# A change to a kernel

A Trainium2 kernel in raw Bass. Each change is traced through the code before it is run; then its result is given, and at the end why.

## The inputs

The reference program's inputs, by name, type and shape:

~~~text
L0_attn_x: float32 [1, 2048, 128]
L0_attn_W_disp: float32 [128, 256]
L0_attn_W_val: float32 [128, 128]
L0_attn_rel_pos_emb: float32 [64, 16]
L0_attn_W_strain: float32 [16, 16]
L0_attn_W_pos: float32 [16, 16]
L0_attn_W_bond: float32 [16, 1]
L0_attn_W_dmg: float32 [16, 16]
L0_attn_b_dmg: float32 [16]
L0_attn_W_dmg_out: float32 [16, 1]
L0_attn_b_dmg_out: float32 [1]
L0_attn_W_cproj: float32 [128, 128]
L0_ffn_m1: float32 [128, 64]
L0_ffn_m2: float32 [64, 8, 64]
L0_ffn_mb: float32 [8, 64]
L0_ffn_w1: float32 [128, 8, 64]
L0_ffn_w2: float32 [64, 8, 128]
L0_ffn_b2: float32 [128]
L1_attn_in_proj_w: float32 [512, 128]
L1_attn_out_proj_w: float32 [128, 256]
L1_attn_conv_w_f: float32 [256, 4]
L1_attn_conv_b_f: float32 [256]
L1_attn_x_proj_w_f: float32 [40, 256]
L1_attn_dt_proj_w_f: float32 [256, 8]
L1_attn_dt_proj_b_f: float32 [256]
L1_attn_A_log_f: float32 [256, 16]
L1_attn_D_f: float32 [256]
L1_attn_conv_w_r: float32 [256, 4]
L1_attn_conv_b_r: float32 [256]
L1_attn_x_proj_w_r: float32 [40, 256]
L1_attn_dt_proj_w_r: float32 [256, 8]
L1_attn_dt_proj_b_r: float32 [256]
L1_attn_A_log_r: float32 [256, 16]
L1_attn_D_r: float32 [256]
L1_ffn_Wg: float32 [128, 128]
L1_ffn_bg: float32 [128]
L1_ffn_We: float32 [8, 128, 128]
L1_ffn_be: float32 [8, 128]
L2_attn_in_proj_w: float32 [384, 128]
L2_attn_in_proj_b: float32 [384]
L2_attn_out_proj_w: float32 [128, 128]
L2_attn_out_proj_b: float32 [128]
L2_attn_Qp_w: float32 [64, 128]
L2_attn_Qp_b: float32 [64]
L2_attn_Kp_w: float32 [64, 128]
L2_attn_Kp_b: float32 [64]
L2_attn_Vp_w: float32 [128, 128]
L2_attn_Vp_b: float32 [128]
L2_attn_lam: float32 []
L2_attn_ff1_w: float32 [512, 128]
L2_attn_ff1_b: float32 [512]
L2_attn_ff2_w: float32 [128, 512]
L2_attn_ff2_b: float32 [128]
L2_attn_ln1_g: float32 [128]
L2_attn_ln1_b: float32 [128]
L2_attn_ln2_g: float32 [128]
L2_attn_ln2_b: float32 [128]
L2_ffn_w1_w: float32 [512, 128]
L2_ffn_w1_s: float32 [512]
L2_ffn_w2_w: float32 [512, 128]
L2_ffn_w2_s: float32 [512]
L2_ffn_h1_w: float32 [512, 512]
L2_ffn_h1_s: float32 [512]
L2_ffn_h2_w: float32 [512, 512]
L2_ffn_h2_s: float32 [512]
L2_ffn_w3_w: float32 [128, 512]
L2_ffn_w3_s: float32 [128]
L3_attn_w_qkv: float32 [384, 128]
L3_attn_w_o: float32 [128, 128]
L3_ffn_w_gate: int32 [384, 128]
L3_ffn_w_up: int32 [384, 128]
L3_ffn_w_down: int32 [128, 384]
~~~

## The kernel

This version passes the check below. Parts that the changes do not touch are left out, as marked.

~~~python
from contextlib import ExitStack
import concourse.bass as bass
from concourse import mybir
P = 128
T = 2048
TB = T // P
C = 128
CH = 512
NCH = T // CH
F32 = mybir.dt.float32
BF16 = mybir.dt.bfloat16
I32 = mybir.dt.int32
# ... lines 13 to 18 left out
        self.eng, self.sem, self.n, self.base = eng, sem, 0, 0
# ... lines 20 to 23 left out
    def enter(self, i, per, first=0):
# ... lines 25 to 29 left out
class Room:
    def __init__(self, nc, ctx, tag):
        self.nc, self.ctx, self.tag = nc, ctx, tag
    def sb(self, name, shape, dt=F32):
        return self.ctx.enter_context(self.nc.sbuf_tensor(f"{self.tag}_{name}", shape, dt))
    def sem(self, name):
        return self.ctx.enter_context(self.nc.semaphore(f"{self.tag}_{name}"))
# ... lines 37 to 42 left out
    g.ident = r.sb("ident", [P, P])
    g.ones = r.sb("ones", [P, P])
    g.eps = r.sb("eps", [P, 1])
    g.ps = ctx.enter_context(nc.psum_tensor("ps", [P, 8 * CH], F32))
# ... lines 47 to 62 left out
def layernorm_transpose(nc, g, tag, load=None, src=None, affine=None, natural=None, transposed=True):
    src = g.X if src is None else src
    with ExitStack() as ctx:
# ... lines 66 to 73 left out
        steps, var_ready, std_ready = r.sem("steps"), r.sem("var_ready"), r.sem("std_ready")
# ... lines 75 to 78 left out
        with nc.Block() as block:
# ... lines 80 to 85 left out
            def _(dve):
# ... lines 87 to 103 left out
                for b in range(0, TB, 2):
                    ins = dve.tensor_scalar(xn[:, b, :], src[:, b, :], mv[:, b, 0:1], rs[:, b:b + 1], ALU.subtract, ALU.mult)
# ... lines 106 to 132 left out
def bond_attention(nc, g, I):
    NH, HS, BD, W = 16, 8, 16, 64
# ... lines 135 to 142 left out
    ND, NP_, NBT = 5, 3, 4
    D_AT = (3, 4, 5, 6, 7)
    RING = (4, 5, 6)
    VB = 7
    with ExitStack() as ctx:
        r = Room(nc, ctx, "l0a")
        A = r.sb("A", [P, 2, 2, PAD + T])
# ... lines 150 to 152 left out
        wv = r.sb("wv", [C, C])
# ... lines 154 to 162 left out
        with ExitStack() as ctx2:
# ... lines 164 to 171 left out
            wo = r2.sb("wo", [P, 2])
# ... lines 173 to 254 left out
        dd = r.sb("diff_dve", [P, ND, 4, CH])
# ... lines 256 to 258 left out
        E = r.sb("exps", [P, 4, W, HH])
# ... lines 260 to 262 left out
        O = r.sb("o", [P, 4, C])
        OT = r.sb("oT", [C, CH])
# ... lines 265 to 270 left out
        maxd, expd = r.sem("max_done"), r.sem("exp_done")
# ... lines 272 to 281 left out
        def slot(s):
# ... lines 283 to 289 left out
        def window(s):
            p, q, hf, dg, k, n = place(s)
            first = A[:, hf, k, q * CH + 16 * dg + n + 1:q * CH + 16 * dg + n + 2]
            return bass.AP(first.tensor, first.offset, [list(first.ap[0]), [4, 4], [1, CH]])
        with nc.Block() as block:
# ... lines 295 to 391 left out
            def _(dve):
# ... lines 393 to 396 left out
                def values_copy(q, shifted):
                    u = use("v", q, shifted)
                    dve.wait_ge(filled, u + 1)
                    src = bank(RING[u % len(RING)]).rearrange("p (b h e) -> p b h e", b=4, e=HS)
# ... lines 401 to 491 left out
                for s in range(NT):
# ... lines 493 to 503 left out
                    src = window(s)
                    if k == 0:
                        dve.tensor_tensor(out, src, bank(0).unsqueeze(1).broadcast_to([P, 4, CH]), ALU.subtract).then_inc(diff_dve, 1)
                    else:
                        for c in range(4):
                            d = 16 * dg + 4 * c + n
                            ins = dve.scalar_tensor_tensor(out[:, c, :], src[:, c, :], pos[:, d:d + 1], bank(1), ALU.add, ALU.subtract)
# ... lines 511 to 569 left out
def masked_ffn(nc, g, I):
# ... lines 571 to 573 left out
    with ExitStack() as ctx:
# ... lines 575 to 597 left out
        lr_ps, lr_sb, const, steps = r.sem("lr_in_psum"), r.sem("lr_copied"), r.sem("const_ready"), r.sem("steps")
        lgt, up, hot, tied, act_ready = r.sem("logits_in_psum"), r.sem("mid_in_psum"), r.sem("equal_found"), r.sem("priority_ready"), r.sem("mid_masked")
        tr, mt, yps, xad, eqd = r.sem("mid_transposed"), r.sem("midT_copied"), r.sem("y_in_psum"), r.sem("x_added"), r.sem("logits_read")
        xb = r.sem("x_biased")
        with nc.Block() as block:
# ... lines 603 to 614 left out
            def _(pe):
# ... lines 616 to 628 left out
                def back(b):
# ... lines 630 to 664 left out
            def _(dve):
# ... lines 666 to 668 left out
                def mask(b):
# ... lines 670 to 674 left out
                    ins = dve.tensor_tensor(grp(eq[:, b % 2, :]), lg, mx[:, b % 2, :].unsqueeze(2).broadcast_to([P, D1, D2]), ALU.is_equal)
# ... lines 676 to 688 left out
                def finish(b):
                    dve.wait_ge(yps, b + 1)
                    dve.tensor_tensor(g.X[:, b, :], g.X[:, b, :], g.ps[:, (6 + b % 2) * CH:(6 + b % 2) * CH + C], ALU.add).then_inc(xad, 1)
# ... lines 692 to 700 left out
def mamba(nc, g, I):
    DI, NS, KW, R = 256, 16, 4, 8
    HV = DI // P
# ... lines 704 to 706 left out
    with ExitStack() as ctx:
# ... lines 708 to 741 left out
        with ExitStack() as ctx1:
# ... lines 743 to 749 left out
            ed, ud, ld_, steps, asteps, dtd = r1.sem("exp_done"), r1.sem("u_done"), r1.sem("ln_done"), r1.sem("steps"), r1.sem("act_steps"), r1.sem("dt_done")
            aready, stored = r1.sem("a_exp"), r1.sem("bc_stored")
            with nc.Block() as block:
# ... lines 753 to 815 left out
                def _(dve):
# ... lines 817 to 821 left out
                    for n in range(2 * HV):
# ... lines 823 to 826 left out
                        for k in range(1, KW):
                            ins = dve.scalar_tensor_tensor(xc[:, i, h, :], xi[:, h, at[k]:at[k] + T], cw[:, i, h, k:k + 1], xc[:, i, h, :],
# ... lines 829 to 852 left out
        with ExitStack() as ctx2:
# ... lines 854 to 870 left out
            with nc.Block() as block:
# ... lines 872 to 912 left out
                def _(dve):
                    step = Steps(dve, s1)
                    def scan(m):
                        gr, i, half, n, h = place(m)
                        view = slice(None, None, -1) if i else slice(None)
                        first = 0.0 if gr % 2 == 0 else state[:, i, n * HV + h:n * HV + h + 1]
# ... lines 919 to 954 left out
        with ExitStack() as ctx3:
            r3 = Room(nc, ctx3, "l1o")
            sz = r3.sb("sz", [P, HV, T])
            zps, szd, gd, yps, xad = r3.sem("z_in_psum"), r3.sem("silu_done"), r3.sem("gated"), r3.sem("y_in_psum"), r3.sem("x_added")
# ... lines 959 to 990 left out
def gated_experts(nc, g, I):
    E = 8
    with ExitStack() as ctx:
# ... lines 994 to 997 left out
        be = r.sb("be", [E, C])
# ... lines 999 to 1017 left out
        const, steps, lps, sub, expd, hot = r.sem("const_ready"), r.sem("steps"), r.sem("logits_in_psum"), r.sem("max_subtracted"), r.sem("exp_done"), r.sem("expert_known")
        otr, ocp, zps, zrd, bps, bcp = r.sem("onehot_transposed"), r.sem("onehot_copied"), r.sem("z_in_psum"), r.sem("z_read"), r.sem("bias_in_psum"), r.sem("bias_copied")
        xad, yd, probd, psteps = r.sem("x_added"), r.sem("chosen_done"), r.sem("prob_ready"), r.sem("pool_steps")
        with nc.Block() as block:
            @block.gpsimd
            def _(pool):
# ... lines 1024 to 1026 left out
                for b in range(TB):
# ... lines 1028 to 1031 left out
                    pool.tensor_tensor(g.X[:, b, :], g.X[:, b, :], acc[:, b % 2, :], ALU.add).then_inc(xad, 1)
            @block.tensor
            def _(pe):
# ... lines 1035 to 1041 left out
                mm.then_inc(otr, 1)
# ... lines 1043 to 1054 left out
            def _(act):
                act.wait_ge(sub, 1)
                act.activation(ex[:, :, :], lg[:, :, :], ACT.Exp).then_inc(expd, 1)
                act.wait_ge(otr, 1)
                act.copy(ohT[:, :, :].rearrange("e b t -> e (b t)"), g.ps[0:E, T:2 * T]).then_inc(ocp, 1)
                for b in range(TB):
                    act.wait_ge(bps, b + 1)
                    if b >= 2:
                        act.wait_ge(xad, b - 1)
                    act.copy(acc[:, b % 2, :], g.ps[:, (4 + b % 2) * CH:(4 + b % 2) * CH + C]).then_inc(bcp, 1)
            @block.vector
            def _(dve):
                step = Steps(dve, steps)
                for q in range(NCH):
                    dve.wait_ge(lps, q + 1)
                    last = dve.tensor_tensor(lg[:, 4 * q:4 * q + 4, :], g.ps[:, q * CH:(q + 1) * CH].rearrange("p (b c) -> p b c", c=C),
                                             bg[:, :].unsqueeze(1).broadcast_to([P, 4, C]), ALU.add)
                step(last)
                bc = lambda v: v.unsqueeze(2).broadcast_to([P, TB, C])
# ... lines 1074 to 1077 left out
                step(dve.tensor_tensor(eq[:, :, :], eq[:, :, :], pri[:, :].unsqueeze(1).broadcast_to([P, TB, C]), ALU.mult))
# ... lines 1079 to 1081 left out
                dve.wait_ge(expd, 1)
                step(dve.tensor_reduce(pr[:, :], ex[:, :, :], AX, ALU.add))
                step(dve.reciprocal(pr[:, :], pr[:, :]))
                dve.sem_inc(probd, 1)
                for b in range(TB):
                    o = (b % 2) * 2 * CH
                    dve.wait_ge(zps, b + 1)
                    dve.tensor_tensor(z[:, b % 2, :, :], g.ps[:, o:o + 2 * CH].rearrange("p (e f) -> p e f", e=E),
                                      oh[:, b, :].unsqueeze(2).broadcast_to([P, E, C]), ALU.mult).then_inc(zrd, 1)
                    dve.wait_ge(zrd, b + 1)
# ... lines 1092 to 1098 stand in the diff
    KR = PR + 3
    G4 = NH // 4
    QC = 1024
    with ExitStack() as ctx:
        r = Room(nc, ctx, tag)
        Qs = r.sb("Qs", [KR, 2, 4, T], BF16)
        Ks = r.sb("Ks", [KR, 2, 4, T], BF16)
        stacked = [r.sem("stacked0"), r.sem("stacked1")]
# ... lines 1107 to 1112 stand in the diff
        over = rg.sb("over", [1, 1], I32)
        mp = rg.sb("guard_parts", [NH, 3, T], BF16)
        mparts = nc.dram_tensor(f"{tag}_mparts", [3, NH, T], BF16, kind="Internal").ap()
        def split_guard(dve, step, split):
            for p_ in range(3):
                step(dve.tensor_copy(mp[:, p_, :], mT[:, :]))
                if p_ < 2:
                    step(dve.tensor_tensor(mT[:, :], mT[:, :], mp[:, p_, :], ALU.subtract))
            dve.sem_inc(split, 1)
# ... lines 1122 to 1126 left out
        def stack(sp, i, hg, slot, sem):
            heads = slice(hg * 4 * HS, (hg + 1) * 4 * HS)
            for a in range(3):
                for b in range(3):
                    rows = slice((3 * a + b) * HS, (3 * a + b + 1) * HS)
                    dst, part = ((Qs, a), (Ks, b))[i]
                    sp.dma_start(dst[rows, slot, :, :], parts[i, part, heads, :].rearrange("(h e) t -> e h t", e=HS)).then_inc(sem, 16)
        def stack_guard(sp, hg, slot, sem):
            sp.dma_start(Qs[PR:KR, slot, :, :], mparts[:, hg * 4:hg * 4 + 4, :]).then_inc(sem, 16)
        with ExitStack() as ctx1:
            r1 = Room(nc, ctx1, tag + "p")
# ... lines 1138 to 1144 stand in the diff
            qps, qcp, steps, split, stored = r1.sem("qk_in_psum"), r1.sem("qk_copied"), r1.sem("steps"), r1.sem("split"), [r1.sem("parts_stored0"), r1.sem("parts_stored1")]
            vps, vcp, onesd, ones_in = r1.sem("v_in_psum"), r1.sem("v_copied"), r1.sem("ones_ready"), r1.sem("ones_stacked")
            squared, selr, nps, kmd, und, ups = r1.sem("squared"), r1.sem("head_rows"), r1.sem("norms_in_psum"), r1.sem("kmax_done"), r1.sem("guard_done"), r1.sem("guards_in_row")
            gsplit, gstored = r1.sem("guard_split"), r1.sem("guard_stored")
            with nc.Block() as block:
                @block.gpsimd
                def _(pool):
                    pool.memset(sel[:, :], 1.0).then_inc(selr, 1)
                    pool.wait_ge(selr, 1)
                    pool.affine_select(out=sel[:, :], in_=sel[:, :], compare_op=ALU.is_ge, fill=0.0, base=0, pattern=[[-HS, NH]],
                                       channel_multiplier=1).then_inc(selr, 1)
                    pool.wait_ge(selr, 2)
                    pool.affine_select(out=sel[:, :], in_=sel[:, :], compare_op=ALU.is_ge, fill=0.0, base=HS - 1, pattern=[[HS, NH]],
                                       channel_multiplier=-1).then_inc(selr, 1)
                @block.tensor
                def _(pe):
                    for i in range(2):
                        for q in range(NCH):
                            mm = pe.matmul(g.ps[:, i * T + q * CH:i * T + (q + 1) * CH], wqkv[:, i, :], g.hT[:, q * CH:(q + 1) * CH],
# ... lines 1164 to 1166 left out
                    for i in (1, 2):
# ... lines 1168 to 1170 left out
                        for q in range(NCH):
                            mm = pe.matmul(g.ps[0:NH, T + q * CH:T + (q + 1) * CH], sel[:, :], sq[:, q * CH:(q + 1) * CH], start=True, stop=True)
# ... lines 1173 to 1177 left out
                    pe.matmul(g.ps[0:1, T:T + NH], kmax[:, 1:2], g.ident[0:NH, 0:NH], start=True, stop=True).then_inc(ups, 1)
                @block.scalar
                def _(act):
                    for i, s in enumerate((q_scale, k_scale)):
                        act.wait_ge(qps, i + 1)
                        b = 0.0 if bias is None else bias[i]
                        act.activation(f32[:, i, :], g.ps[:, i * T:(i + 1) * T], ACT.Identity, bias=b, scale=s).then_inc(qcp, 1)
                    for n, (i, s) in enumerate(((1, k_scale), (0, q_scale))):
# ... lines 1186 to 1188 left out
                        act.activation(sq[:, :], g.ps[:, i * T:(i + 1) * T], ACT.Square, bias=b, scale=s).then_inc(squared, 1)
                    act.wait_ge(nps, 2)
                    act.activation(mT[:, :], g.ps[0:NH, T:2 * T], ACT.Sqrt, scale=kmax[:, 0:1]).then_inc(und, 1)
                @block.vector
                def _(dve):
# ... lines 1194 to 1196 left out
                    for i in range(2):
                        dve.wait_ge(qcp, i + 1)
                        for q in range(NCH):
                            cols = slice(q * CH, (q + 1) * CH)
# ... lines 1201 to 1208 left out
                        if i == 0:
                            dve.wait_ge(nps, 1)
                            dve.tensor_reduce(kmax[:, 0:1], g.ps[0:NH, T:2 * T], AX, ALU.max).then_inc(kmd, 1)
# ... lines 1212 to 1214 left out
                    dve.sem_inc(und, 1)
# ... lines 1216 to 1224 left out
                    else:
                        for b in range(TB):
                            ins = dve.tensor_tensor(Va[:, b, :, 0:HS], g.ps[:, b * P:(b + 1) * P].rearrange("p (h e) -> p h e", e=HS),
# ... lines 1228 to 1230 left out
                def _(sp):
                    sp.wait_ge(onesd, 1)
                    sp.dma_start(Ks[PR:KR, :, :, :].rearrange("p s h t -> p (s h) t"),
                                 onesb[:, :].unsqueeze(1).broadcast_to([3, 2 * 4 * NCH, CH])).then_inc(ones_in, 16)
# ... lines 1235 to 1249 left out
        with ExitStack() as ctx2:
            r2 = Room(nc, ctx2, tag + "m")
            mx = r2.sb("mx", [P, NH, TB])
            sps, mxd, tr, steps, split, mst = r2.sem("scores_in_psum"), r2.sem("max_done"), r2.sem("max_transposed"), r2.sem("steps"), r2.sem("split"), r2.sem("max_stored")
            gstk = r2.sem("group_stacked")
            with nc.Block() as block:
                @block.tensor
                def _(pe):
                    flag = pe.value_load(over[0:1, 0:1], min_val=0, max_val=1)
                    with pe.If(flag > 0):
                        for k in range(2):
                            pe.wait_ge(stacked[k], STACK)
                        for h in range(NH):
                            if h % 4 == 0:
                                pe.wait_ge(gstk, 16 * 2 * 9 * (h // 4 + 1))
                            with pe.Fori(0, TB // 2) as j:
                                for k in range(2):
# ... lines 1267 to 1270 left out
                                    mm.then_inc(sps, 1)
                        pe.wait_ge(mxd, NH * TB + 2)
                        for b in range(TB):
                            mm = pe.transpose(g.ps[0:NH, b * P:(b + 1) * P], mx[:, :, b], g.ident[:, :])
                        mm.then_inc(tr, 1)
                @block.vector
                def _(dve):
                    flag = dve.value_load(over[0:1, 0:1], min_val=0, max_val=1)
                    with dve.If(flag > 0):
                        dve.sem_inc(mxd, 2)
                        for h in range(NH):
                            with dve.Fori(0, TB // 2) as j:
                                for k in range(2):
                                    dve.wait_ge(sps, j * 2 + (h * TB + k + 1))
                                    dve.tensor_reduce(mx[:, h, bass.ds(j * 2 + k, 1)], g.ps[:, k * T:(k + 1) * T], AX, ALU.max, negate=True).then_inc(mxd, 1)
                        dve.wait_ge(tr, 1)
                        step = Steps(dve, steps)
                        step(dve.tensor_copy(mT[:, :], g.ps[0:NH, 0:T]))
                        split_guard(dve, step, split)
                @block.sync
                def _(sp):
                    flag = sp.value_load(over[0:1, 0:1], min_val=0, max_val=1)
                    with sp.If(flag > 0):
                        for k in range(2):
                            sp.wait_ge(stacked[k], STACK)
                        for hg in range(G4):
                            if hg:
                                sp.wait_ge(mxd, hg * 4 * TB + 2)
                            for i in range(2):
                                stack(sp, i, hg, 0, gstk)
                        store_guard(sp, split, mst)
                        for i in range(2):
                            stack(sp, i, 0, 0, gstk)
                        for slot in range(2):
                            stack_guard(sp, slot, slot, gstk)
                        sp.wait_ge(gstk, 16 * (2 * 9 * (G4 + 1) + 2))
        ctxg.close()
        with ExitStack() as ctx3:
# ... lines 1309 to 1347 stand in the diff
                            mm = pe.matmul(g.ps[:, slot * QC + c * CH:slot * QC + (c + 1) * CH],
                                           Ks[:, hg % 2, j, kt * P:(kt + 1) * P],
                                           Qs[:, hg % 2, j, qc * QC + c * CH:qc * QC + (c + 1) * CH], start=True, stop=True)
                        mm.then_inc(sps, 1)
                    def values(n, c):
                        seg, kt = divmod(n, TB)
                        hg = seg // NQ
                        if c == 0:
                            pe.wait_ge(expd, 4 * n + 4)
                        if kt == 0 and seg:
                            pe.wait_ge(accr[c], seg)
                        for j in range(4):
                            mm = pe.matmul(g.ps[32 * j:32 * j + HS + 1, ACC + c * CH:ACC + (c + 1) * CH],
# ... lines 1361 to 1438 stand in the diff
    SPREAD = 90.0
    with ExitStack() as ctx:
        r = Room(nc, ctx, "cut")
        at = r.sb("at", [P, 2, TB])
        lo = r.sb("lo", [P, 2, TB])
        hi = r.sb("hi", [P, 2, TB])
        w = r.sb("width", [P, 2, TB])
# ... lines 1446 to 1454 left out
        steps, sdr, probe, counted, okd, okps = r.sem("steps"), r.sem("std_ready"), r.sem("probe_ready"), r.sem("act_counted"), r.sem("rows_ok"), r.sem("ok_in_psum")
        with nc.Block() as block:
            @block.scalar
            def _(act):
                act.activation(sd[:, :], var, ACT.Sqrt).then_inc(sdr, 1)
                with act.Fori(0, ITERS) as i:
                    for b in range(A, TB):
# ... lines 1462 to 1465 left out
                        act.activation(junka[:, b % 2, :], E[:, b, :], ACT.Sign, bias=nt[:, b:b + 1], accum_out=at[:, 1, b:b + 1]).then_inc(counted, 1)
                    act.wait_ge(counted, i * A + A)
            @block.vector
            def _(dve):
# ... lines 1470 to 1481 left out
                with dve.Fori(0, ITERS) as i:
# ... lines 1483 to 1490 left out
                    dve.sem_inc(probe, 1)
# ... lines 1492 to 1522 left out
def find_rest(dve, steps, E, cut, need, room, found, kept):
    rest, top, place, drop = room
    step = Steps(dve, steps)
# ... lines 1526 to 1528 left out
    for b in range(TB):
        e = E[:, b, :]
        below = rest[:, b % 2, :]
        if b >= 2:
            dve.wait_ge(kept, b - 1)
# ... lines 1534 to 1537 left out
        dve.sem_inc(found, 1)
def keep_by_bisection(dve, steps, E, kk, room, kept):
# ... lines 1540 to 1542 left out
    step = Steps(dve, steps)
# ... lines 1544 to 1549 left out
    with dve.Fori(0, ITERS) as i:
# ... lines 1551 to 1570 left out
    dve.sem_inc(kept, TB)
def dual_attention(nc, g, I):
    R, DFF = 64, 512
    K = DFF // P
    KEEP = max(1, int(T * 0.2))
    with ExitStack() as ctx:
        r = Room(nc, ctx, "l2a")
        dense = r.sb("dense", [P, TB, C])
# ... lines 1579 to 1584 stand in the diff
            bqk = r0.sb("bqk", [P, 2])
            bv = r0.sb("bv", [P, C])
            def load(sp, s):
                sp.dma_start(w[:, :, :].rearrange("c i o -> c (i o)"), I["L2_attn_in_proj_wT"]).then_inc(s, 16)
                sp.dma_start(bqk[:, :], I["L2_attn_in_proj_b"][0:2 * C].rearrange("(i p) -> p i", p=P), allow_slow_non_contiguous=True).then_inc(s, 16)
                sp.dma_start(bv[:, :], I["L2_attn_in_proj_b"][2 * C:3 * C].rearrange("(a c) -> a c", a=1).broadcast_to([P, C])).then_inc(s, 16)
                sp.dma_start(bp[:, 0:1], I["L2_attn_Qp_b"].rearrange("(p a) -> p a", a=1), allow_slow_non_contiguous=True).then_inc(s, 16)
                sp.dma_start(bp[:, 1:2], I["L2_attn_Kp_b"].rearrange("(p a) -> p a", a=1), allow_slow_non_contiguous=True).then_inc(s, 16)
                sp.dma_start(lam[:, 0:1], I["L2_attn_lam"].rearrange("(p a) -> p a", a=1).broadcast_to([P, 1]), allow_slow_non_contiguous=True).then_inc(s, 16)
                return 6
            layernorm_transpose(nc, g, "ln4", load)
            prep = r0.sem("bias_scaled")
            QS = 8 ** -0.5
            with nc.Block() as block:
                @block.vector
                def _(dve):
                    dve.tensor_scalar(bqk[:, 0:1], bqk[:, 0:1], QS, None, ALU.mult).then_inc(prep, 1)
                    dve.tensor_scalar(bp[:, 0:1], bp[:, 0:1], R ** -0.5, None, ALU.mult)
                    dve.tensor_scalar(lam[:, 1:2], lam[:, 0:1], -1.0, None, ALU.mult).then_inc(prep, 1)
                @block.scalar
# ... lines 1605 to 1622 stand in the diff
                def _(sp):
                    rest_loads = 0
                    def ld(dst, src, slow=False):
                        nonlocal rest_loads
                        rest_loads += 1
                        sp.dma_start(dst, src, allow_slow_non_contiguous=slow).then_inc(rest, 16)
                    sp.dma_start(wo[:, :], I["L2_attn_out_proj_wT"]).then_inc(first, 16)
                    for i, nm in enumerate(("out_proj_b", "Vp_b", "ff2_b", "ln1_g", "ln1_b", "ln2_g", "ln2_b")):
                        v = I["L2_attn_" + nm].rearrange("(a c) -> a c", a=1).broadcast_to([P, C])
                        if i == 0:
                            sp.dma_start(rows[:, i, :], v).then_inc(first, 16)
                        else:
                            ld(rows[:, i, :], v)
                    ld(wp[:, 0, :], I["L2_attn_Qp_wT"])
                    ld(wp[:, 1, :], I["L2_attn_Kp_wT"])
                    ld(wv[:, :], I["L2_attn_Vp_wT"])
                    ld(f1[:, :], I["L2_attn_ff1_wT"])
                    ld(f2[:, :, :], I["L2_attn_ff2_wT"].rearrange("(k p) c -> p k c", p=P))
                    ld(b1[:, :], I["L2_attn_ff1_b"].rearrange("(k p) -> p k", p=P), slow=True)
# ... lines 1642 to 1661 stand in the diff
            V = r1.sb("V", [P, TB, C])
            mx = r1.sb("mx", [P, TB])
            Z = r1.sb("Z", [P, TB])
            ssum = r1.sb("ssum", [P, TB])
            st = r1.sb("bn", [P, TB, 2, 6])
            mv = r1.sb("meanvar", [P, TB, 2])
            cut = r1.sb("cut", [P, TB])
            need = r1.sb("need", [P, TB])
            general = r1.sb("general", [1, 1], I32)
            with ExitStack() as ctx2:
                r2 = Room(nc, ctx2, "l2q")
                qk = r2.sb("qk", [P, 2, T])
                zero, qps, qcp, vps, vcp = r2.sem("zeroed"), r2.sem("qk_in_psum"), r2.sem("qk_copied"), r2.sem("v_in_psum"), r2.sem("v_copied")
                sps, mxd, exd = r2.sem("scores_in_psum"), r2.sem("max_done"), r2.sem("exp_done")
                smp = r2.sem("sampled")
                with nc.Block() as block:
                    @block.gpsimd
                    def _(pool):
                        pool.memset(qk[R:P, :, :], 0.0).then_inc(zero, 1)
                    @block.tensor
                    def _(pe):
                        for i in range(2):
                            for q in range(NCH):
                                mm = pe.matmul(g.ps[0:R, i * T + q * CH:i * T + (q + 1) * CH], wp[:, i, :], g.hT[:, q * CH:(q + 1) * CH],
# ... lines 1686 to 1688 left out
                        for b in range(TB):
                            mm = pe.matmul(g.ps[:, b * P:(b + 1) * P], g.hT[:, b * P:(b + 1) * P], wv[:, :], start=True, stop=True)
# ... lines 1691 to 1693 left out
                        for b in range(TB):
# ... lines 1695 to 1702 left out
                            mm.then_inc(sps, 1)
                    @block.scalar
                    def _(act):
                        for i, s in enumerate((R ** -0.5, 1.0)):
                            act.wait_ge(qps, i + 1)
                            act.activation(qk[0:R, i, :], g.ps[0:R, i * T:(i + 1) * T], ACT.Identity, bias=bp[:, i:i + 1], scale=s).then_inc(qcp, 1)
# ... lines 1709 to 1714 left out
                    def _(dve):
                        dve.wait_ge(vps, 1)
                        dve.tensor_tensor(V[:, :, :], g.ps[:, 0:T].rearrange("p (b c) -> p b c", c=C),
                                          rows[:, 1, :].unsqueeze(1).broadcast_to([P, TB, C]), ALU.add).then_inc(vcp, 1)
                        def sample(b):
                            dve.wait_ge(exd, b + 1)
                            for k in range(2):
                                ins = dve.bn_stats(st[:, b, k, :], E[:, b, k * (T // 2):(k + 1) * (T // 2):2])
                            ins.then_inc(smp, 1)
                        for b in range(TB):
                            dve.wait_ge(sps, b + 1)
# ... lines 1726 to 1734 left out
            with ExitStack() as ctx3:
                r3 = Room(nc, ctx3, "l2v")
                NPT = 3
                pT = r3.sb("pT", [P, NPT, CH])
# ... lines 1739 to 1743 left out
                kept, found, summed, gsteps, fsteps = r3.sem("rows_kept"), r3.sem("rest_found"), r3.sem("rows_summed"), r3.sem("general_steps"), r3.sem("fast_steps")
                tr, pcp, ops, ocp, otr, fin, steps, rsr = r3.sem("p_transposed"), r3.sem("p_copied"), r3.sem("values_done"), r3.sem("values_copied"), r3.sem("values_transposed"), r3.sem("sparse_done"), r3.sem("steps"), r3.sem("str")
                with nc.Block() as block:
                    @block.tensor
                    def _(pe):
                        def back(q):
# ... lines 1750 to 1756 left out
                        def turn(n):
                            q, kt = divmod(n, TB)
# ... lines 1759 to 1766 left out
                        def weigh(n):
                            q, kt = divmod(n, TB)
# ... lines 1769 to 1810 left out
                    def _(dve):
# ... lines 1812 to 1822 left out
                        for q in range(NCH):
                            dve.wait_ge(otr, q + 1)
                            for j in range(4):
                                b = 4 * q + j
                                ins = dve.scalar_tensor_tensor(dense[:, b, :], g.ps[:, (6 + q % 2) * CH + j * P:(6 + q % 2) * CH + (j + 1) * P],
                                                               ssum[:, b:b + 1], dense[:, b, :], ALU.mult, ALU.add)
                            ins.then_inc(fin, 1)
        with ExitStack() as ctx4:
# ... lines 1831 to 1833 left out
            tr, add, fps, rel, yps, yd = r4.sem("src_transposed"), r4.sem("src_added"), r4.sem("ff_in_psum"), r4.sem("relu_done"), r4.sem("y_in_psum"), r4.sem("y_done")
# ... lines 1835 to 1882 left out
def ternary_ffn(nc, g, I):
    H = 512
    K = H // P
    with ExitStack() as ctx:
# ... lines 1887 to 1910 left out
        yps, ysc, xad = r.sem("y_in_psum"), r.sem("y_scaled"), r.sem("x_added")
        N1 = K * NCH
        with nc.Block() as block:
            @block.tensor
            def _(pe):
# ... lines 1916 to 1925 left out
                for layer in range(2):
                    src = a if layer == 0 else b_
# ... lines 1928 to 1977 left out
def int8_ffn(nc, g, I):
    H = 384
    K = H // P
    import numpy as np
    SCALE = float(np.float32(1.0 / 127.0))
    with ExitStack() as ctx:
# ... lines 1984 to 1998 left out
        yps, xad = r.sem("y_in_psum"), r.sem("x_added")
        N1 = K * NCH
        with nc.Block() as block:
            @block.tensor
            def _(pe):
                def down(t):
                    pe.wait_ge(had, K * (t // 4 + 1))
                    if t >= 2:
                        pe.wait_ge(xad, t - 1)
# ... lines 2008 to 2010 left out
                    mm.then_inc(yps, 1)
# ... lines 2012 to 2032 left out
            def _(dve):
# ... lines 2034 to 2040 left out
                for t in range(TB):
                    dve.wait_ge(yps, t + 1)
                    dve.tensor_tensor(g.X[:, t, :], g.X[:, t, :], g.ps[:, (4 + t % 2) * CH:(4 + t % 2) * CH + C], ALU.add).then_inc(xad, 1)
def plain_attention(nc, g, I):
    S = T
    with ExitStack() as ctx:
        r = Room(nc, ctx, "l3a")
        w = r.sb("wqkv", [C, 3, C])
        wo = r.sb("wo", [C, C])
        def load(sp, s):
            sp.dma_start(w[:, :, :].rearrange("c i o -> c (i o)"), I["L3_attn_w_qkvT"]).then_inc(s, 16)
# ... lines 2052 to 2073 stand in the diff
                                      g.ps[:, T + q * CH:T + (q + 1) * CH].rearrange("p (b c) -> p b c", c=C), ALU.add).then_inc(xad, 1)
def store_output(nc, g, out):
    with ExitStack() as ctx:
        r = Room(nc, ctx, "out")
        stored = r.sem("stored")
        with nc.Block() as block:
            @block.sync
            def _(sp):
# ... lines 2082 to 2090 left out
def build_program(nc, I, out, layers=LAYERS):
    g = Shared()
    with ExitStack() as ctx:
        setup_shared(nc, ctx, g, I["L0_attn_x"])
        for i, layer in enumerate(layers):
# ... lines 2096 to 2123 left out
    I = {k[3:]: nc.dram_tensor(k, a.shape, mybir.dt.from_np(a.dtype), kind="ExternalInput").ap() for k, a in arrays.items()}
# ... lines 2125 to 2128 left out
~~~

## The check

Each version is built for the chip and then run in the instruction-level simulator with its race detector on. The run must end, and the outputs must be finite and agree with the reference within bounds. A version can fail by a data race, a semaphore race, a deadlock, NaN or inf, wrong values, a read of memory that it has not written, or a refusal by the build. The simulator fills memory that was never written with NaN and refuses most reads of bytes that still belong to an earlier tile.

## Change 1, to the kernel above

~~~diff
--- before.py
+++ after.py
@@ -1092,7 +1092,7 @@
                     if b >= 2:
                         dve.wait_ge(xad, b - 1)
                     dve.tensor_reduce(y[:, b % 2, :], z[:, b % 2, :, :].rearrange("p e f -> p f e"), AX, ALU.add).then_inc(yd, 1)
-def head_attention(nc, g, tag, wqkv, bias, q_scale, k_scale, out_scale, O):
+def head_attention(nc, g, tag, wqkv, bias, q_scale, k_scale, out_scale, OT):
     BOUND = 40.0
     NH, HS = 16, 8
     PR = 9 * HS
@@ -1107,6 +1107,7 @@
         STACK = 16 * (2 * 9 + 1)
         Va = r.sb("Va", [P, TB, NH, HS + 1])
         parts = nc.dram_tensor(f"{tag}_parts", [2, 3, P, T], BF16, kind="Internal").ap()
+        sums = nc.dram_tensor(f"{tag}_sums", [NH, HS + 1, T], F32, kind="Internal").ap()
         ctxg = ctx.enter_context(ExitStack())
         rg = Room(nc, ctxg, tag + "g")
         mT = rg.sb("guard", [NH, T])
@@ -1138,7 +1139,7 @@
             f32 = r1.sb("f32", [P, 2, T])
             pt = r1.sb("pt", [P, 2, 3, CH], BF16)
             onesb = r1.sb("onesb", [3, CH], BF16)
-            sq = O[:, :, :].rearrange("p b c -> p (b c)")
+            sq = OT
             sel = r1.sb("head_of_row", [P, NH])
             kmax = r1.sb("kmax", [NH, 2])
             umax = r1.sb("umax", [1, NH + 1])
@@ -1309,39 +1310,26 @@
             r3 = Room(nc, ctx3, tag + "e")
             NPT, NST = 8, 3
             pT = r3.sb("pT", [P, NPT, QC])
-            oT = r3.sb("oT", [P, QC])
-            rc = r3.sb("rc", [P, 4, 4])
+            oT = r3.sb("oT", [P, 2, QC])
+            den = r3.sb("denominators", [C, 2, QC])
             sps, expd, accr = r3.sem("scores_in_psum"), r3.sem("exp_done"), [r3.sem("acc_read0"), r3.sem("acc_read1")]
             pvd = [r3.sem("pv_done0"), r3.sem("pv_done1")]
-            otr, xrd, steps, azero = r3.sem("o_transposed"), r3.sem("o_read"), r3.sem("steps"), r3.sem("acc_zeroed")
+            steps, azero, kept, back = r3.sem("steps"), r3.sem("acc_zeroed"), r3.sem("sums_stored"), r3.sem("sums_loaded")
             ACC = NST * QC
             SEG = TB * 4
             NQ = T // QC
             NSEG = G4 * NQ
-            XKT = (4, 6)
-            XTURN = [4 * kt + i for i, kt in enumerate(XKT)]
-            TURNS = SEG + 2
-            assert TURNS % NST == 0 and QC == 2 * CH
-            def turn_of(kt, j):
-                return 4 * kt + j + sum(kt >= x for x in XKT)
+            assert QC == 2 * CH
             with nc.Block() as block:
                 @block.tensor
                 def _(pe):
-                    def slot_free(seg, turn):
-                        before = seg * TURNS + turn - NST
-                        s_, t_ = divmod(before, TURNS)
-                        if before < 0 or (t_ in XTURN and s_ == 0):
-                            return
-                        if t_ in XTURN:
-                            pe.wait_ge(xrd, 2 * (s_ - 1) + XTURN.index(t_) + 1)
-                        else:
-                            pe.wait_ge(expd, s_ * SEG + t_ - sum(t_ > x for x in XTURN) + 1)
                     def scores(n, j):
                         seg, kt = divmod(n, TB)
                         hg, qc = divmod(seg, NQ)
-                        turn = turn_of(kt, j)
+                        turn = 4 * n + j
                         slot = turn % NST
-                        slot_free(seg, turn)
+                        if turn >= NST:
+                            pe.wait_ge(expd, turn - NST + 1)
                         if kt == 0 and qc == 0 and j == 0:
                             pe.wait_ge(stacked[hg % 2], STACK * (hg // 2 + 1))
                         for c in range(QC // CH):
@@ -1361,78 +1349,62 @@
                                            Va[:, kt, hg * 4 + j, :], pT[:, (4 * n + j) % NPT, c * CH:(c + 1) * CH],
                                            start=(kt == 0), stop=(kt == TB - 1))
                         mm.then_inc(pvd[c], 1)
-                    def sums_back(seg, i, slot):
-                        pe.wait_ge(accr[i], seg + 1)
-                        for b in range(4):
-                            mm = pe.transpose(g.ps[:, slot * QC + b * P:slot * QC + (b + 1) * P], oT[:, i * CH + b * P:i * CH + (b + 1) * P],
-                                              g.ident[:, :])
-                        mm.then_inc(otr, 1)
                     pe.wait_ge(azero, 1)
                     for j in range(4):
                         scores(0, j)
                     for n in range(NSEG * TB):
-                        seg, kt = divmod(n + 1, TB)
-                        more = n + 1 < NSEG * TB
-                        if more and seg and kt in XKT:
-                            i = XKT.index(kt)
-                            slot_free(seg, XTURN[i])
-                            sums_back(seg - 1, i, XTURN[i] % NST)
                         for c in range(2):
-                            if more:
+                            if n + 1 < NSEG * TB:
                                 scores(n + 1, 2 * c)
                                 scores(n + 1, 2 * c + 1)
                             values(n, c)
-                    pe.wait_ge(expd, NSEG * SEG)
-                    for i in range(2):
-                        sums_back(NSEG - 1, i, i)
                 @block.sync
                 def _(sp):
-                    for hg in range(2, G4):
-                        sp.wait_ge(expd, (hg - 1) * NQ * SEG)
-                        for i in range(2):
-                            stack(sp, i, hg, hg % 2, stacked[hg % 2])
-                        stack_guard(sp, hg, hg % 2, stacked[hg % 2])
+                    for seg in range(NSEG):
+                        hg, qc = divmod(seg, NQ)
+                        if qc == 0 and 1 <= hg < G4 - 1:
+                            sp.wait_ge(expd, hg * NQ * SEG)
+                            for i in range(2):
+                                stack(sp, i, hg + 1, (hg + 1) % 2, stacked[(hg + 1) % 2])
+                            stack_guard(sp, hg + 1, (hg + 1) % 2, stacked[(hg + 1) % 2])
+                        cols = slice(qc * QC, (qc + 1) * QC)
+                        for c in range(2):
+                            sp.wait_ge(accr[c], seg + 1)
+                        for j in range(4):
+                            sp.dma_start(sums[hg * 4 + j, :, cols], oT[32 * j:32 * j + HS + 1, seg % 2, :]).then_inc(kept, 16)
+                        sp.wait_ge(kept, 16 * 4 * (seg + 1))
+                        rows = slice(hg * 4 * HS, (hg + 1) * 4 * HS)
+                        sp.dma_start(OT[rows, cols], sums[hg * 4:hg * 4 + 4, 0:HS, cols]).then_inc(back, 16)
+                        sp.dma_start(den[rows, qc, :], sums[hg * 4:hg * 4 + 4, HS:HS + 1, cols].broadcast_to([4, HS, QC])).then_inc(back, 16)
                 @block.scalar
                 def _(act):
-                    with act.Fori(0, NSEG // 2) as pair:
-                        for u in range(2 * TB):
-                            odd, kt = divmod(u, TB)
-                            for j in range(4):
-                                slot = turn_of(kt, j) % NST
-                                act.wait_ge(sps, pair * (2 * SEG) + (odd * SEG + 4 * kt + j + 1))
-                                if j == 0:
-                                    act.wait_ge(pvd[1], pair * (2 * TB) + (odd * TB + kt + 1))
-                                act.activation(pT[:, (4 * kt + j) % NPT, :], g.ps[:, slot * QC:(slot + 1) * QC], ACT.Exp).then_inc(expd, 1)
+                    for n in range(NSEG * TB):
+                        for j in range(4):
+                            turn = 4 * n + j
+                            slot = turn % NST
+                            act.wait_ge(sps, turn + 1)
+                            if j == 0 and turn >= NPT:
+                                act.wait_ge(pvd[1], (turn - NPT) // 4 + 1)
+                            act.activation(pT[:, turn % NPT, :], g.ps[:, slot * QC:(slot + 1) * QC], ACT.Exp).then_inc(expd, 1)
                 @block.vector
                 def _(dve):
                     step = Steps(dve, steps)
                     dve.memset(g.ps[:, ACC:ACC + QC], 0.0).then_inc(azero, 1)
-                    dve.sem_inc(pvd[1], NPT // 4)
-                    def finish(seg, i, slot):
+                    def finish(seg):
                         hg, qc = divmod(seg, NQ)
-                        dve.wait_ge(otr, 2 * seg + i + 1)
-                        o = g.ps[:, slot * QC:slot * QC + CH].rearrange("p (b j e) -> p b j e", b=4, e=32)
-                        b0 = qc * (QC // P) + 4 * i
-                        step(dve.reciprocal(rc[:, :, :], o[:, :, :, HS]))
-                        for j in range(4):
-                            h = hg * 4 + j
-                            ins = dve.scalar_tensor_tensor(O[:, b0:b0 + 4, h * HS:(h + 1) * HS], o[:, :, j, 0:HS], out_scale,
-                                                           rc[:, :, j].unsqueeze(2).broadcast_to([P, 4, HS]), ALU.mult, ALU.mult)
-                        step(ins)
-                        dve.sem_inc(xrd, 1)
+                        rows, cols = slice(hg * 4 * HS, (hg + 1) * 4 * HS), slice(qc * QC, (qc + 1) * QC)
+                        dve.wait_ge(back, 32 * (seg + 1))
+                        step(dve.reciprocal(den[rows, qc, :], den[rows, qc, :]))
+                        step(dve.scalar_tensor_tensor(OT[rows, cols], OT[rows, cols], out_scale, den[rows, qc, :], ALU.mult, ALU.mult))
                     for seg in range(NSEG):
+                        if seg >= 2:
+                            dve.wait_ge(kept, 16 * 4 * (seg - 1))
+                        for c in range(2):
+                            dve.wait_ge(pvd[c], (seg + 1) * TB)
+                            dve.tensor_copy(oT[:, seg % 2, c * CH:(c + 1) * CH], g.ps[:, ACC + c * CH:ACC + (c + 1) * CH]).then_inc(accr[c], 1)
                         if seg:
-                            for i in range(2):
-                                finish(seg - 1, i, XTURN[i] % NST)
-                        for c in range(2):
-                            dve.wait_ge(pvd[c], (seg + 1) * TB + (NPT // 4 if c else 0))
-                            dve.tensor_copy(oT[:, c * CH:(c + 1) * CH], g.ps[:, ACC + c * CH:ACC + (c + 1) * CH]).then_inc(accr[c], 1)
-                    for i in range(2):
-                        finish(NSEG - 1, i, i)
-def transpose_blocks(pe, g, src, first, sem):
-    for b in range(TB):
-        mm = pe.transpose(g.ps[:, first + b * P:first + (b + 1) * P], src[:, b, :], g.ident[:, :])
-    mm.then_inc(sem, 1)
+                            finish(seg - 1)
+                    finish(NSEG - 1)
 def find_cut(nc, g, E, kk, Z, var, cut, need, general):
     ITERS, A = 6, TB // 2
     AIM = kk - 4.4
@@ -1579,6 +1551,15 @@
         bp = r.sb("bp", [R, 2])
         lam = r.sb("lam", [P, 2])
         sc = r.sb("sc", [P, 2])
+        wo = r.sb("wo", [C, C])
+        wp = r.sb("wp", [C, 2, R])
+        wv = r.sb("wv", [C, C])
+        rows = r.sb("rows", [P, 7, C])
+        f1 = r.sb("f1", [C, DFF])
+        f2 = r.sb("f2", [P, K, C])
+        b1 = r.sb("b1", [P, K])
+        ctxo = ctx.enter_context(ExitStack())
+        OT = Room(nc, ctxo, "l2").sb("OT", [C, T])
         with ExitStack() as ctx0:
             r0 = Room(nc, ctx0, "l2h")
             w = r0.sb("wqkv", [C, 3, C])
@@ -1605,18 +1586,10 @@
                 def _(act):
                     act.wait_ge(prep, 2)
                     act.activation(sc[:, :], lam[:, :], ACT.Sigmoid)
-            head_attention(nc, g, "l2m", w, (bqk[:, 0:1], bqk[:, 1:2], bv[:, :]), QS, 1.0, 1.0, dense)
-        wo = r.sb("wo", [C, C])
-        wp = r.sb("wp", [C, 2, R])
-        wv = r.sb("wv", [C, C])
-        rows = r.sb("rows", [P, 7, C])
-        f1 = r.sb("f1", [C, DFF])
-        f2 = r.sb("f2", [P, K, C])
-        b1 = r.sb("b1", [P, K])
+            head_attention(nc, g, "l2m", w, (bqk[:, 0:1], bqk[:, 1:2], bv[:, :]), QS, 1.0, 1.0, OT)
         with ExitStack() as ctx0:
             r0 = Room(nc, ctx0, "l2o")
-            OT = r0.sb("OT", [C, T])
-            tr, cp, yps, dd = r0.sem("o_transposed"), r0.sem("o_copied"), r0.sem("y_in_psum"), r0.sem("dense_done")
+            yps, dd = r0.sem("y_in_psum"), r0.sem("dense_done")
             first, rest = r0.sem("projection_loaded"), r0.sem("rest_loaded")
             with nc.Block() as block:
                 @block.sync
@@ -1642,20 +1615,17 @@
                     sp.wait_ge(rest, 16 * rest_loads)
                 @block.tensor
                 def _(pe):
-                    transpose_blocks(pe, g, dense, 0, tr)
                     pe.wait_ge(first, 32)
-                    pe.wait_ge(cp, 1)
                     for b in range(TB):
                         pe.matmul(g.ps[:, T + b * P:T + (b + 1) * P], OT[:, b * P:(b + 1) * P], wo[:, :], start=True, stop=True).then_inc(yps, 1)
                 @block.vector
                 def _(dve):
-                    dve.wait_ge(tr, 1)
-                    dve.tensor_copy(OT[:, :], g.ps[:, 0:T]).then_inc(cp, 1)
                     dve.wait_ge(first, 32)
                     for q in range(NCH):
                         dve.wait_ge(yps, 4 * q + 4)
                         dve.tensor_tensor(dense[:, 4 * q:4 * q + 4, :], g.ps[:, T + q * CH:T + (q + 1) * CH].rearrange("p (b c) -> p b c", c=C),
                                           rows[:, 0, :].unsqueeze(1).broadcast_to([P, 4, C]), ALU.add).then_inc(dd, 1)
+        ctxo.close()
         with ExitStack() as ctx1:
             r1 = Room(nc, ctx1, "l2s")
             E = r1.sb("E", [P, TB, T])
@@ -2052,22 +2022,17 @@
             sp.dma_start(wo[:, :], I["L3_attn_w_oT"]).then_inc(s, 16)
             return 2
         layernorm_transpose(nc, g, "ln6", load)
-        O = r.sb("O", [P, TB, C])
+        OT = r.sb("OT", [C, T])
         hid = C ** -0.5
-        head_attention(nc, g, "l3h", w, None, hid * 8 ** -0.5, hid, hid * (S / (S - 1.0) ** 0.5) * S ** -0.5 * hid, O)
-        OT = r.sb("OT", [C, T])
-        tr, cp, yps, xad = r.sem("o_transposed"), r.sem("o_copied"), r.sem("y_in_psum"), r.sem("x_added")
+        head_attention(nc, g, "l3h", w, None, hid * 8 ** -0.5, hid, hid * (S / (S - 1.0) ** 0.5) * S ** -0.5 * hid, OT)
+        yps, xad = r.sem("y_in_psum"), r.sem("x_added")
         with nc.Block() as block:
             @block.tensor
             def _(pe):
-                transpose_blocks(pe, g, O, 0, tr)
-                pe.wait_ge(cp, 1)
                 for b in range(TB):
                     pe.matmul(g.ps[:, T + b * P:T + (b + 1) * P], OT[:, b * P:(b + 1) * P], wo[:, :], start=True, stop=True).then_inc(yps, 1)
             @block.vector
             def _(dve):
-                dve.wait_ge(tr, 1)
-                dve.tensor_copy(OT[:, :], g.ps[:, 0:T]).then_inc(cp, 1)
                 for q in range(NCH):
                     dve.wait_ge(yps, 4 * q + 4)
                     dve.tensor_tensor(g.X[:, 4 * q:4 * q + 4, :], g.X[:, 4 * q:4 * q + 4, :],
~~~

### Trace

1. The hunks in order.
 - `head_attention` takes `OT` in place of `O`.
 - New DRAM tensor `sums` [16, 9, 2048].
 - `sq = OT` as [C, T] scratch.
 - `oT` grows to [P, 2, 1024], `den` [128, 2, 1024] is new, `rc` goes. Semaphores `otr`, `xrd` go; `kept`, `back` come.
 - PE drops `sums_back`; turns become `4 * n + j`.
 - SP gains a per-segment store and reload.
 - ACT is unrolled; the `pvd[1]` head start of 2 goes.
 - DVE `finish` works on `OT` and `den`.
 - `transpose_blocks` goes.
 - In `dual_attention` the weights move before the attention, and `OT` sits in `ctxo`, closed later.
 - `plain_attention` allocates `OT` before the call. Both tails lose `tr`, `cp`.

2. `sq = OT`. The writer is `act.activation(sq[:, :], ...)`, 128 x 2048 fp32, and `OT` is [C, T] with C = 128, so the shape fits. Its readers lie in the ctx1 block; the reload into `OT` lies in a later block.

3. PE turns. `slot = turn % 3`. Turns 0, 1, 2 do not wait for `expd`. Turn 3 waits `expd >= 1`, the exp of turn 0, same slot. Turn 4n+6 waits 4n+4. The last, turn 511, waits 509. ACT reads slot `turn % NST` after `sps >= turn + 1`. Three slots of 1024 fp32 take banks 0 to 5 and ACC takes 6 and 7, so the regions are apart.

4. ACT's pT ring. Is a pT slot overwritten while PE reads it? n = 2, j = 0: turn 8, wait `pvd[1] >= 1`, so `values(0, 1)` is complete, and `values(0, 0)` with it, since matmuls complete in program order. At n = 127 the wait is 126, which frees the pair of n = 125. For n = 0 and 1 no wait is needed. The removed `dve.sem_inc(pvd[1], NPT // 4)` was the offset of two, and DVE's wait drops the same two. The counts agree.

5. Could PE and ACT lock up? At trip n PE issues `scores(n+1, 0)` and `(n+1, 1)`, waiting expd 4n+2 and 4n+3, then `values(n, 0)`, waiting 4n+4. The exps of n need `sps` from `scores(n, j)`, issued in trip n-1, and `pvd[1] >= n-1`, given by trip n-2. No cycle. `values` at kt = 0 waits `accr[c] >= seg`, from DVE's copy of the segment before.

6. SP reloads of stacks. G4 = 4, NQ = 2, SEG = 64. At seg 2 (hg 1): wait `expd >= 128`, all exps of hg 0, then hg 2 goes into slot 0. At seg 4 (hg 2): wait 256, hg 3 goes into slot 1. Each adds 18 + 1 DMAs, 304 = STACK. PE waits for 608 at seg 4 and seg 6. SP reaches seg 2 after the stores of seg 1, which need only PE's seg 1, so no cycle arises.

7. `kept`. Four stores per segment, 64 in all; SP itself waits `kept >= 64 * (seg + 1)` before the reload and before any next store. DVE at seg 2 waits 64, at seg 7 waits 384. The segments' increments never mix, and `oT[:, seg % 2]` is free two segments later. The DRAM write is complete before it is read. This place holds.

8. `back`. Two DMAs per segment, 32 in all:
 `sp.dma_start(OT[rows, cols], ...).then_inc(back, 16)` and `sp.dma_start(den[rows, qc, :], ...).then_inc(back, 16)`.
 Only DVE waits: `dve.wait_ge(back, 32 * (seg + 1))`. Question: can the reloads of segment s+1 be issued while those of s are in flight? SP's next steps are `accr[c] >= s + 2`, four stores, and `kept >= 64 * (s + 2)`. Does `accr` at s+2 imply that reload s has landed? DVE's loop at seg s+1 copies first, raising `accr` to s+2, and only then calls `finish(s)`, which waits for `back`. Before those copies DVE has run `finish(s-1)`, which covers `back >= 32 * s` only.

9. Numbers for s = 0. SP issues the reloads of 0, wanting 32. DVE at seg 1 copies, `accr` = 2, then stands at `back >= 32` in `finish(0)`. SP, without waiting on `back`, stores segment 1, sees `kept >= 128`, and issues the reloads of 1 on the same `back`. Nothing on the page requires the first 32 to have arrived. The increments of reload 1 can then make up part of the 32 while an engine's share of reload 0 is outstanding. Do the intervening stores on the same SP queue order it? The Trainium skill on DMA says completion is not FIFO per issuing engine, and that two DMAs in flight on one semaphore let a wait pass before the earlier one has landed. A `kept` completion counts the stores' increments, not those of the reload on `back`; and its strongly ordered increment covers only the engines that the stores use, while each increment of `back` comes from its own set (9 against 32 and 4 rows).

10. The same at a middle and the last trip. s = 3: `finish(3)` waits 128, and reload 4 may be issued once `accr` = 5 and `kept` = 320. s = 7: the wait is 256, the total, and safe. So seven of eight waits are ambiguous. On an ordinary run one segment of compute separates the two reloads, so values would likely come out right; the missing order remains.

11. Other places. DVE's fused op reads `OT[rows, cols]` and `den[rows, qc, :]`, both starting at partition 32·hg, one quadrant; legal. `step` on the reciprocal orders the second op. Do the reloads touch what `finish` reads? Different rows or columns per segment, so no further conflict.

12. Reload shapes: [32, 1024] against [4, 8, 1024], equal element counts; the other printed DMAs match dim for dim. The Trainium skill does not say whether the builder demands equal shapes, so this is a residual H risk. Stores match at [9, 1024].

13. Space in ctx3: Qs and Ks 64 KiB, Va 9, pT 32, oT 8, den 8, OT 8, dense 8, moved weights about 9, g.X and g.hT 16: near 162 KiB plus small tiles, below 208. `ctxo` opens after the weights and closes before `E`, last in, first out. Weight loads stay in the later block.

14. Tails: PE reads `OT` in a later block than DVE's last `finish`, which waited for the full `back`.

15. Ranking: the one fault the lines show is the `back` wait that the next segment's increments can meet, present from segment 0 and independent of values. A shape refusal is possible but unsupported. The forecast is a semaphore race on `back`.

Verdict before the run: it fails with a semaphore race (chance of passing: 22 in 100).

### Result

The version failed with a semaphore race.

~~~text
SemaphoreRace: SP (I-13881) increments semaphore 132:l2me_sums_loaded from 32 to 48 and is not ordered after DVE (I-15141)'s wait for it >= 32, which can be met by SP (I-13872) (incremented it to 16), SP (I-13873) (incremented it to 32) and also by SP (I-13873) (incremented it to 32) and this update: on hardware the wait may pass after either.
~~~

## Why change 1 failed

Another version passed the same check. Against the failing version:

~~~diff
--- before.py
+++ after.py
@@ -1314,7 +1314,7 @@
             den = r3.sb("denominators", [C, 2, QC])
             sps, expd, accr = r3.sem("scores_in_psum"), r3.sem("exp_done"), [r3.sem("acc_read0"), r3.sem("acc_read1")]
             pvd = [r3.sem("pv_done0"), r3.sem("pv_done1")]
-            steps, azero, kept, back = r3.sem("steps"), r3.sem("acc_zeroed"), r3.sem("sums_stored"), r3.sem("sums_loaded")
+            steps, azero, kept, back = r3.sem("steps"), r3.sem("acc_zeroed"), r3.sem("sums_stored"), [r3.sem("sums_loaded0"), r3.sem("sums_loaded1")]
             ACC = NST * QC
             SEG = TB * 4
             NQ = T // QC
@@ -1374,8 +1374,8 @@
                             sp.dma_start(sums[hg * 4 + j, :, cols], oT[32 * j:32 * j + HS + 1, seg % 2, :]).then_inc(kept, 16)
                         sp.wait_ge(kept, 16 * 4 * (seg + 1))
                         rows = slice(hg * 4 * HS, (hg + 1) * 4 * HS)
-                        sp.dma_start(OT[rows, cols], sums[hg * 4:hg * 4 + 4, 0:HS, cols]).then_inc(back, 16)
-                        sp.dma_start(den[rows, qc, :], sums[hg * 4:hg * 4 + 4, HS:HS + 1, cols].broadcast_to([4, HS, QC])).then_inc(back, 16)
+                        sp.dma_start(OT[rows, cols], sums[hg * 4:hg * 4 + 4, 0:HS, cols]).then_inc(back[seg % 2], 16)
+                        sp.dma_start(den[rows, qc, :], sums[hg * 4:hg * 4 + 4, HS:HS + 1, cols].broadcast_to([4, HS, QC])).then_inc(back[seg % 2], 16)
                 @block.scalar
                 def _(act):
                     for n in range(NSEG * TB):
@@ -1393,7 +1393,7 @@
                     def finish(seg):
                         hg, qc = divmod(seg, NQ)
                         rows, cols = slice(hg * 4 * HS, (hg + 1) * 4 * HS), slice(qc * QC, (qc + 1) * QC)
-                        dve.wait_ge(back, 32 * (seg + 1))
+                        dve.wait_ge(back[seg % 2], 32 * (seg // 2 + 1))
                         step(dve.reciprocal(den[rows, qc, :], den[rows, qc, :]))
                         step(dve.scalar_tensor_tensor(OT[rows, cols], OT[rows, cols], out_scale, den[rows, qc, :], ALU.mult, ALU.mult))
                     for seg in range(NSEG):
~~~

The message names SP's I-13872 and I-13873, likely the two reloads of segment 0 (`OT[rows, cols]` and `den[rows, qc, :]`), and I-13881, likely the first reload of segment 1: two `accr` waits, four stores and one `kept` wait fill the seven ids between. All increment the one `back` by 16. DVE's `dve.wait_ge(back, 32 * (seg + 1))` in `finish(0)` wants 32. That can come from I-13872 and I-13873, or from I-13873 and I-13881 while the `OT` reload is outstanding.

Nothing forces I-13881 after that wait: at segment 1 DVE runs both `tensor_copy(...).then_inc(accr[c], 1)` before `finish(seg - 1)`, and SP never waits on `back`.

The repair gives each parity its own semaphore: `back[seg % 2]`, waited for at `32 * (seg // 2 + 1)`. Reload s+2 needs `accr >= s + 3`, set by the copies of segment s+2, which follow `finish(s)`. So no increment beyond the awaited pair can arrive early, and the race is cured.

The rule is the message's; the Trainium skill on DMA likewise asks for one semaphore per in-flight slot. Chip harm is unclear: the same page makes an increment land after earlier writes of its own engine, so segment 1's stores may order the reload if they use its engines. Not run.

The trace in hindsight. The forecast was right. Step 9 decided it, with step 8 finding that the `accr` copies precede `finish(s)`; its case s = 0 is the pair in the message.

Step 9's engine argument is weak: "each increment of `back` comes from its own set (9 against 32 and 4 rows)". By the DMA page's rule for engine counts the stores would take the lowest 9 engines and the reloads the lowest 4, which lie inside those 9. So the sets nest, and the argument shows no gap; the checker's missing order stands without it.

The seven ambiguous waits of step 10 recount correctly. The passing version keeps the reload shapes, so step 12's doubt about the build is settled. Step 12's "the other printed DMAs match dim for dim" is false: the load of `onesb` into `Ks[PR:KR, :, :, :]` sets [3, 8, 2048] against [3, 32, 512], and it stands in the kernel that passed before the change, so the printed code already spoke against that doubt. It also keeps `kept`, `pvd` and the early weights.

To carry over. When DMAs for successive segments share one completion semaphore, check that the next segment's DMAs cannot be issued until the consumer has passed its wait for the previous ones, or until the increments of the previous ones have arrived; if neither is ensured, wait for the total of all that can be in flight, or use one semaphore per DMA group in flight.
